# A change to a kernel

A Trainium2 kernel in Tile for eight cores. Each change is traced through the code before it is run; then its result is given, and at the end why.

## The inputs

From the reference program:

~~~python
kernel_name = 'mk_xattn_seq_d2_seqx_r4_04096b'
~~~

The reference program's inputs, by name, type and shape, before any split over the cores:

~~~text
x: bfloat16 [32, 112, 320]
ctx_2048: bfloat16 [32, 375, 512]
fside_S_0: bfloat16 [112]
L0_xattn_Wq: bfloat16 [320, 320]
L0_xattn_Wk: bfloat16 [320, 512]
L0_xattn_Wv: bfloat16 [320, 512]
L0_xattn_Wk_ip: bfloat16 [320, 512]
L0_xattn_Wv_ip: bfloat16 [320, 512]
L0_xattn_Wo: bfloat16 [320, 320]
L0_xattn_bo: bfloat16 [320]
L1_xattn_W_q: bfloat16 [320, 320]
L1_xattn_W_k: bfloat16 [512, 320]
L1_xattn_W_v: bfloat16 [512, 320]
L1_xattn_W_k_ip: bfloat16 [512, 320]
L1_xattn_W_v_ip: bfloat16 [512, 320]
L1_xattn_W_out: bfloat16 [320, 320]
L1_xattn_b_out: bfloat16 [320]
~~~

## The kernel

This version passes the check below. Parts that the changes do not touch are left out, as marked.

~~~python
import ml_dtypes
import numpy as np
from concourse import mybir
import concourse.bass as bass
F32 = mybir.dt.float32
BF = mybir.dt.bfloat16
AF = mybir.ActivationFunctionType
ALU = mybir.AluOpType
AX = mybir.AxisListType
I32 = mybir.dt.int32
SH = ("core_a", "core_b", "hbm")
NB, S, C, T, E, H = 4, 112, 320, 375, 512, 20
TXT0, TXT1 = 77, 371
KP = 400
OFF = (0, 128, 192)
OFFQ = (OFF, (0, 128, 256))
ROWS0 = (128, 128, 119)
ROWS1 = (128, 128, 115)
ROWSU = (128, 128, 116)
LIM0 = (4.0 * 60.0) ** 2
LIM1 = (4.0 * 37.0) ** 2
RK0, RX, RV0, RWO, RL1 = 7500.0, 5400.0, 9500.0, 21000.0, 22500.0
RC = (5800.0, 12800.0, 14300.0, 16500.0)
DUE0 = (38400.0, 20500.0, 69000.0, 101300.0)
DUE1 = (53500.0, 74900.0, 111000.0, 125600.0)
EOFF = (20000.0, 16500.0, 24100.0, 2800.0)
SLACK = 130.0
STICK = 1340.0
LEAVE = 860.0
C1 = 8.0 * float(np.log(2.0))
Z1 = 256.0
def input_shard_spec():
    return {"x": (SH, None, None), "ctx_2048": (SH, None, None)}
def _tables():
    p = np.arange(128)
    k = p % 32
    ident = np.eye(128)
    bones = (p[:, None] // 16 == p[None, :] // 16)
    ipm = [((k >= 16 + 4 * b) & (k < 20 + 4 * b)) * 1.0 for b in range(NB)]
    def strip(cols):
        t = np.zeros((128, 72))
        for c, v in cols.items():
            t[:, c] = v
        return t
    mt = (p < 77) * 1.0
    ss = [strip({31: mt, 32: 1 - mt}), strip({32: 1.0}), strip({31: (p == 115), 39: (p == 115)}), strip({31: 1.0})] + [strip({31: m}) for m in ipm] + \
        [strip({31: p < 115})]
    c = np.arange(32)
    def sel(f):
        return np.concatenate([f(k[:, None], c[None, :], g) for g in range(5)], 1) * 1.0
    s0 = sel(lambda r, c, g: r == 2 * g + c // 16)
    s1 = sel(lambda r, c, g: ((r == g) & (c < 16)) | ((r == 8 + g) & (c >= 16)))
    s4 = sel(lambda r, c, g: (r == g) & (c < 16))
    fx = np.zeros((2 + NB, 128, 32))
    fx[0, :, 8], fx[0, :, 9:] = mt, (1 - mt)[:, None]
    fx[1, :, 9:] = 1.0
    for b in range(NB):
        fx[2 + b, :, 4:] = ipm[b][:, None]
    tb = np.concatenate([ident, bones] + ss + [s0, s1, s4] + list(fx), 1).astype(np.float32).astype(ml_dtypes.bfloat16)
    mA = (p // 16 % 2 == 0) * 1.0
    fl = np.where((k >= 8) & (k < 13), 1e-12, 1.0)
    tf = np.stack([mA, 1 - mA, mt, 1 - mt, fl] + [0.25 * m for m in ipm] + ipm, 1)
    return np.ascontiguousarray(tb), np.ascontiguousarray(tf.astype(np.float32))
def kernel(tc, ins, outs):
    nc = tc.nc
    out = outs[0]
    tb_np, tf_np = _tables()
    tb_d = nc.inline_tensor(tb_np)
    tf_d = nc.inline_tensor(tf_np)
    cx = ins["ctx_2048"][:, :, :].rearrange("b t c -> (b t) c")
    xf = ins["x"][:, :, :].rearrange("b t c -> (b t) c")
    pools = []
    def pool(name, bufs=1, psum=False):
        cm = tc.psum_pool(name=name, bufs=bufs) if psum else tc.sbuf_pool(name=name, bufs=bufs)
        pools.append(cm)
        return cm.__enter__()
    shr = pool("shr", 1)
    fix = pool("fix", 1)
    cst = pool("cst")
    wk = pool("wk", 2)
    vp = pool("vp", 2)
    pp = pool("pp", 16)
    kp0 = pool("kp0", 2)
    prp = pool("prp", 6)
    psc = pool("psc", 1, True)
    pacc = pool("pacc", 1, True)
    pgen = pool("pgen", 4, True)
    def ct(shape, dt, name):
        return cst.tile(shape, dt, name=name)
    tb = ct([128, tb_np.shape[1]], BF, "tb")
    tf = ct([128, tf_np.shape[1]], F32, "tf")
    ident, bones = tb[:, 0:128], tb[:, 128:256]
    def strip(i, first):
        o = 256 + 72 * i + 31 - first
        return tb[:, o:o + 32]
    def fixed(i):
        o = 256 + 72 * 9 + 480 + 32 * i
        return tb[:, o:o + 32]
    def selm(i, g):
        o = 256 + 72 * 9 + 160 * i + 32 * g
        return tb[:, o:o + 32]
    def pair_tile(name):
        return shr.tile([128, 2, 4, C], BF, name=name, tag=name)
# ... lines 104 to 106 left out
    def wload(t, src):
        nc.sync.dma_start(out=t, in_=src[:, :].rearrange("(k p) c -> p k c", p=128))
        return t
    e0, e1, e2, e3 = [pair_tile(f"e{i}") for i in range(4)]
    WkT, WkiT, WvT, WviT = e0[:, 0], e0[:, 1], e1[:, 1], e1[:, 0]
    sp, ac = nc.sync, nc.scalar
    xT = ct([128, 3, 448], BF, "xT")
# ... lines 114 to 118 left out
    def wT(t, src):
        sp.dma_start_transpose(t, src[:, :])
    def ctx_piece(a, b):
        sp.dma_start_transpose(ctxT[:, :, a:b], cx[a:b, :])
    def rows320(q, t, src):
        q.dma_start(out=t[:, 0:2, :], in_=src[0:256, :].rearrange("(k p) c -> p k c", p=128))
        q.dma_start(out=t[0:64, 2, :], in_=src[256:320, :])
# ... lines 126 to 152 left out
    Wout = ct([128, 5, C], BF, "Wout")
# ... lines 154 to 163 left out
    zeros = ct([128, 512], BF, "zeros")
# ... lines 165 to 171 left out
    U = ct([128, NB, 3, TXT1 + 1], BF, "U")
# ... lines 173 to 180 left out
    res = ct([S, NB, C], BF, "res")
    def gen():
        return pgen.tile([128, 512], F32, name="gen")
    cnt = [0]
    def evac(o, i, eng=None):
        if eng is None:
            cnt[0] += 1
            eng = "a" if cnt[0] % 2 else "v"
        if eng == "a":
            nc.scalar.activation(o, i, AF.Copy)
        else:
            nc.vector.tensor_copy(o, i)
    def kproj1(b, mc):
        g = gen()
        m = 64 if mc == 2 else 128
        for kc in range(4):
            nc.tensor.matmul(g[0:m, 0:TXT1], Wk1[:, kc, 128 * mc:128 * mc + m], ctxT[:, kc, b * T:b * T + TXT1],
                             start=kc == 0, stop=kc == 3)
        nc.vector.tensor_copy(KT1[0:m, mc, b, 0:TXT1], g[0:m, 0:TXT1])
    def kproj01(dst, b):
        g = gen()
        for t0, t1, i in ((0, TXT0, 0), (TXT0, T, 1)):
            for kc in range(4):
                nc.tensor.matmul(g[:, t0:t1], Wk01[:, i, kc, :], ctxT[:, kc, b * T + t0:b * T + t1], start=kc == 0, stop=kc == 3)
        nc.vector.tensor_copy(dst[64:128, 2, 0:T], g[64:128, 0:T])
        nc.vector.tensor_copy(KT1[0:64, 2, b, 0:TXT1], g[0:64, 0:TXT1])
    def kproj0(dst, b, mc):
        g = gen()
        for t0, t1, W in ((0, TXT0, WkT), (TXT0, T, WkiT)):
            for kc in range(4):
                nc.tensor.matmul(g[:, t0:t1], W[:, kc, OFF[mc]:OFF[mc] + 128], ctxT[:, kc, b * T + t0:b * T + t1],
                                 start=kc == 0, stop=kc == 3)
        nc.vector.tensor_copy(dst[:, mc, 0:T], g[:, 0:T])
    def vproj(W, b, tk):
        g = gen()
        for kc in range(4):
            a = b * T + tk * 128
            nc.tensor.matmul(g[:, 0:C], ctxT[:, kc, a:a + 128], W[:, kc, :], start=kc == 0, stop=kc == 3)
        return g[:, 0:C].rearrange("p (h d) -> p h d", h=H)
    def lim_a(l, b, K):
        m = wk.tile([128, 3], F32, name="mabs")
        nc.vector.tensor_reduce(m[:], K[:, :, 0:T + l], AX.X, ALU.max, apply_absolute_value=True)
        m2 = wk.tile([128, 4], BF, name="m2")
        nc.vector.tensor_tensor(m2[:, 0:3], m[:], m[:], ALU.mult)
        return m2
    def lim_b(l, b, m2):
        g = gen()
        nc.tensor.matmul(g[:, 0:3], bones, m2[:, 0:3], start=True, stop=True)
        r = thr[l][:, b, :]
        nc.vector.tensor_scalar(r, g[:, 0:3], (1.0 / LIM0, 1.0 / LIM1)[l], 1e-20, ALU.mult, ALU.add)
        nc.vector.reciprocal(r, r)
    def q_a(l, b, W, src):
        g = gen()
        for kcs in ((0, 1), (2,)):
            for mc in range(3):
                for kc in kcs:
                    lo = 64 if kc == 2 else 0
                    nc.tensor.matmul(g[:, mc * S:(mc + 1) * S], W[lo:128, kc, OFFQ[l][mc]:OFFQ[l][mc] + 128],
                                     src[lo:128, kc, b * S:(b + 1) * S], start=mc == 0 and kc == 0, stop=kc == 2, skip_group_check=True)
        gq = g[:, 0:3 * S]
        sq = wk.tile([128, 3 * S], BF, name="sq")
        nc.scalar.activation(sq[:], gq, AF.Square)
        qs = wk.tile([128, 3, 2, S], BF, name="qs")
        for e in range(2):
            nc.scalar.activation(qs[:, :, e, :], gq.rearrange("p (m s) -> p m s", m=3), AF.Copy, scale=tf[:, e:e + 1])
        return sq, qs
    def q_b(l, b, sq, qs):
        qn = gen()
        nc.tensor.matmul(qn[:, 0:3 * S], bones, sq[:], start=True, stop=True)
        qv = qn[:, 0:3 * S].rearrange("p (m s) -> p m s", m=3)
        gt = wk.tile([128, 3, S], BF, name="gt")
        nc.vector.tensor_tensor(gt[:], qv, thr[l][:, b, :].unsqueeze(2).broadcast_to([128, 3, S]), ALU.is_le)
        nc.vector.tensor_tensor(q2[l][:, :, b], qs[:], gt[:].unsqueeze(2).broadcast_to([128, 3, 2, S]), ALU.mult)
        nc.vector.tensor_reduce(qmx[l][:, b, :], qv, AX.X, ALU.max)
    G_MC = (0, 0, 1, 1, 2)
    G_R = ((0, 2, 0, 2, 2), (0, 2, 0, 2, 0))
    GO = ((0, 2, 1, 3, 4), (1, 3, 0, 2, 4))
    class Scores:
        def __init__(self, l):
            self.l = l
        def pair(self, b, blks, K):
            ps = psc.tile([128, 2, 512], F32, name="ps")
            p = pp.tile([128, 2, 2, 224], BF, name="p")
            n = len(blks)
            for s, (g, tk) in enumerate(blks):
                mc, r0 = G_MC[g], G_R[self.l][g]
                for r in range(2):
                    lo = 32 * (r0 + r)
                    nc.tensor.matmul(ps[:, r, s * 224:(s + 1) * 224],
                                     K[lo:lo + 32, mc, tk * 128:(tk + 1) * 128],
                                     q2[self.l][lo:lo + 32, mc, b, :, :], start=True, stop=True)
            src = ps[:, :, 0:224 * n].rearrange("p r (s q) -> p s r q", s=n)
            if self.l:
                nc.scalar.activation(p[:, 0:n], src, AF.Exp, scale=0.25, bias=mC1[:])
            else:
                nc.scalar.activation(p[:, 0:n], src, AF.Exp, scale=0.25)
            return [(k, (p, s)) for s, k in enumerate(blks)]
    mC1 = ct([128, 1], F32, "mC1")
    nc.gpsimd.memset(mC1[:], -C1)
    def pv(acc, c0, blocks, rows, stat, first=None, **kw):
        for tk in range(3):
            p, s = blocks[tk]
            n = rows[tk]
            for j in range(4):
                st = tk == 0 if first is None else (first and tk == 0)
                nc.tensor.matmul(acc[32 * j:32 * j + 32, c0:c0 + S], stat(tk, j)[0:n],
                                 p[0:n, s, j // 2, (j % 2) * S:(j % 2 + 1) * S], start=st, stop=tk == 2,
                                 tile_position=(0, 32 * j), skip_group_check=first is not None)
    def spread(i, F, g, o):
        for j in range(4):
            nc.tensor.matmul(o[32 * j:32 * j + 32], selm(i, g)[32 * j:32 * j + 32], F[32 * j:32 * j + 32, :],
                             start=True, stop=True, tile_position=(32 * j, 32 * j))
    def spread_mul(i, F, dst, other, g0, g1):
        n = (g1 - g0) * S
        gx = gen()
        for g in range(g0, g1):
            spread(i, F, g, gx[:, (g - g0) * S:(g - g0 + 1) * S])
        nc.vector.tensor_tensor(dst[:, g0:g1, :], gx[:, 0:n].rearrange("p (g s) -> p g s", s=S), other[:, g0:g1, :], ALU.mult)
    def rsqrt(x, out, name):
        shp = list(x.shape)
        y = wk.tile(shp, F32, name=name + "y")
        t = wk.tile(shp, F32, name=name + "t")
        nc.vector.tensor_scalar(y[:].bitcast(I32), x.bitcast(I32), -0.5, float(0x5F3759DF), ALU.mult, ALU.add)
        for o in (y[:], out):
            nc.vector.scalar_tensor_tensor(t[:], x, -0.5, y[:], ALU.mult, ALU.mult)
            nc.vector.tensor_tensor(t[:], t[:], y[:], ALU.mult)
            nc.vector.scalar_tensor_tensor(o, t[:], 1.5, y[:], ALU.add, ALU.mult)
    wo_e = shr.tile([128, 3, H, 2, 16], BF, name="wo_e", tag="big")
    nc.gpsimd.memset(wo_n[64:128, 2, :], 0.0)
    for cc in range(3):
        nc.gpsimd.tensor_copy(wo_e[:, cc], wo_n[:, cc].rearrange("p (h d) -> p h d", h=H).unsqueeze(2).broadcast_to([128, H, 2, 16]))
    A_, D_, P_ = "act", "dve", "pool"
    class Step:
        def __init__(self, f, pe, posts, deps, due, gen=0, ps=0, take=(), give=(), mode="m"):
            self.mode = mode
            self.f, self.pe, self.posts, self.deps, self.due = f, pe, posts, list(deps), due
            self.use = [("gen", gen), ("ps", ps)]
            self.take, self.give = take, give
            self.done = None
    steps = []
    def add(f, pe, posts=(), deps=(), due=0.0, **kw):
        st = Step(f, pe, list(posts), deps, due, **kw)
        steps.append(st)
        return st
    def at(t):
        st = Step(None, 0, [], [], 0)
        st.done = t
        return st
    SEQ = [[(g, tk) for g in GO[l] for tk in range(3)] for l in range(2)]
    def score_of(i):
        return sorted({k // 2 for k in range(3 * i, 3 * i + 3)})
    RDY = {"k0": at(RK0), "x": at(RX), "v0": at(RV0), "wo": at(RWO), "l1": at(RL1), "ctx": [at(t) for t in RC]}
    def proj0(b, due, st):
        c = [RDY["ctx"][b]]
        def k(mc):
            if mc == 0:
                st["K"] = kp0.tile([128, 3, KP], BF, name="KT0")
                nc.gpsimd.memset(st["K"][:, :, T:KP], 0.0)
                if b:
                    nc.gpsimd.memset(st["K"][0:64, 2, 0:T], 0.0)
            if b and mc == 2:
                kproj01(st["K"], b)
            else:
                kproj0(st["K"], b, mc)
        def v(i):
            if i == 0:
                st["V"] = vp.tile([128, 3, H, 32], BF, name="V0")
                nc.gpsimd.memset(st["V"][:], 0.0)
                nc.scalar.activation(st["V"][:, 0, :, 0:16], vproj(WvT, b, 0), AF.Copy, scale=tf[:, 2:3])
            elif i == 1:
                nc.scalar.activation(st["V"][:, 0, :, 16:32], vproj(WviT, b, 0), AF.Copy, scale=tf[:, 3:4])
            else:
                nc.scalar.activation(st["V"][:, i - 1, :, 16:32], vproj(WviT, b, i - 1), AF.Copy)
        prev = []
        ks = []
        for mc in range(3):
            both = b > 0 and mc == 2
            ks.append(add(lambda mc=mc: k(mc), 780, [(D_, 480)] * (1 + both), c + [RDY["k0"]] + ks[:1] + [k01_step] * both, due - 6000 + 100 * mc, gen=1, take=("kp0",) if mc == 0 else ()))
        la = add(lambda: st.update(m2=lim_a(0, b, st["K"])), 0, [(D_, 1300), (D_, 150)], ks, due - 4500, take=("m2",))
        lb = add(lambda: lim_b(0, b, st["m2"]), 60, [(D_, 130), (D_, 150)], [la], due - 2500, gen=1, give=("m2",))
        qa = add(lambda: st.update(zip(("sq", "qs"), q_a(0, b, WqT, xT))), 550, [(A_, 340), (A_, 430), (A_, 430)], x_steps[b // 2] + wq_steps, due - 4600, gen=1, take=("sq",))
        st["q"] = add(lambda: q_b(0, b, st["sq"], st["qs"]), 180, [(D_, 440), (D_, 440), (D_, 420)], [lb, qa], due - 2000, gen=1, give=("sq",))
        st["k"] = ks
        st["v"] = []
        for i in range(4):
            st["v"].append(add(lambda i=i: v(i), 660, [(A_, 420)], c + [RDY["v0"]] + st["v"][:1], due - 1500 + 1000 * i, gen=1, take=("vp",) if i == 0 else ()))
    def att0(b, due, st, prev):
        d = {}
        q, V = st["q"], st["v"]
        def s(i):
            d.update(sc0.pair(b, SEQ[0][2 * i:2 * i + 2], st["K"]))
        def v(i):
            if i == 0:
                st["A"] = pacc.tile([128, 512], F32, name="accA")
                st["B"] = pacc.tile([128, 512], F32, name="accB")
                st["pvs"] = wk.tile([128, 5, S], BF, name="pvs")
            g = GO[0][i]
            blk = [d[g, tk] for tk in range(3)]
            pv(st["B"], S, blk, ROWS0, lambda tk, j: fixed(min(tk, 1)) if i == 4 else strip(min(tk, 1), 2 * i), first=i == 0)
            if i == 4:
                pv(st["B"], 0, blk, ROWS0, lambda tk, j: st["V"][:, tk, 4 * g + j, :], first=False)
            else:
                pv(st["A"], i * S, blk, ROWS0, lambda tk, j: st["V"][:, tk, 4 * g + j, :])
        def e1():
            st["F"] = wk.tile([128, S], BF, name="F")
            with nc.allow_low_precision(reason="matmul operand"):
                nc.vector.reciprocal(st["F"][:], st["B"][:, S:2 * S])
            st["o0"] = wk.tile([128, 5, S], BF, name="o0")
        def e1b():
            nc.scalar.activation(st["pvs"][:, 0:4, :], st["A"][:, 0:4 * S].rearrange("p (g s) -> p g s", s=S), AF.Copy)
            nc.scalar.activation(st["pvs"][:, 4, :], st["B"][:, 0:S], AF.Copy)
        def e3():
            gx = gen()
            for cc in range(3):
                for i in range(5):
                    nc.tensor.matmul(gx[:, cc * S:(cc + 1) * S], WoT[:, GO[0][i], OFF[cc]:OFF[cc] + 128], st["o0"][:, i, :],
                                     start=i == 0, stop=i == 4)
            nc.vector.tensor_tensor(x1T[:, :, b * S:(b + 1) * S], gx[:, 0:3 * S].rearrange("p (c s) -> p c s", c=3),
                                    xTb[:, :, b * S:(b + 1) * S], ALU.add)
        S_, V_ = [], []
# ... lines 401 to 407 left out
        f0 = add(e1, 0, [(D_, 850)], [V_[4]], e, take=("ep0",))
        f1 = add(e1b, 0, [(A_, 430), (A_, 170)], [V_[4]], e, give=("acc",))
        f2 = [add(lambda g0=g0, g1=g1: spread_mul(0, st["F"], st["o0"], st["pvs"], g0, g1), 58 * (g1 - g0), [(D_, 130 * (g1 - g0))], [f0, f1], e + 1500, gen=1, mode="t")
              for g0, g1 in ((0, 4), (4, 5))]
        st["x1"] = add(e3, 950, [(D_, 450)], f2 + wo_steps + [xb_step], e + 2000, gen=1, give=("ep0",))
    def x_prep(h, c):
        t = pgen.tile([128, 1024], BF, name="gen")
        for b in range(2):
            nc.tensor.transpose(t[:, b * S:(b + 1) * S], x_n[:, 2 * h + b, OFF[c]:OFF[c] + 128], ident[0:S, 0:S])
        evac(xT[:, c, 2 * h * S:2 * (h + 1) * S], t[:, 0:2 * S])
    def wq_prep(c):
        t = pgen.tile([128, 1024], BF, name="gen")
        for r in range(3):
            nc.tensor.transpose(t[:, 128 * r:128 * r + 128], wq_n[:, r, OFF[c]:OFF[c] + 128], ident)
        evac(WqT[:, c, :], t[:, 0:C])
    def xb_prep():
        for i in range(3):
            nc.gpsimd.tensor_scalar(xTb[:, i, :], xT[:, i, :], bo[:, i:i + 1], None, ALU.add)
    def wo_prep(g):
        t = pgen.tile([128, 1024], BF, name="gen")
        for cc in range(3):
            nc.tensor.transpose(t[:, cc * 128:cc * 128 + 128], wo_e[:, cc, 4 * g:4 * g + 4].rearrange("p h u d -> p (h u d)"), ident)
        evac(WoT[:, g, :], t[:, 0:C])
# ... lines 431 to 439 left out
    def warm(n):
        g = gen()
        for i in range(n):
            nc.tensor.matmul(g[:, 0:512], zeros[:, 0:128], zeros[:], start=i == 0, stop=i == n - 1)
    def rn_prep():
        sqS = wk.tile([128, 4, NB, 4], BF, name="sqS")
        ipc = ctxT[:, :, 0:1500].rearrange("p k (b t) -> p k b t", b=NB)[:, :, :, TXT1:T]
        nc.vector.tensor_tensor(sqS[:], ipc, ipc, ALU.mult)
        gn = gen()
        for kc in range(4):
            nc.tensor.matmul(gn[:, 0:16], ones128[:], sqS[:, kc].rearrange("p b t -> p (b t)"), start=kc == 0, stop=kc == 3)
        nm = wk.tile([128, 16], F32, name="nm")
        nc.vector.tensor_scalar(nm[:], gn[:, 0:16], 1e-24, None, ALU.max)
        nr = wk.tile([128, 16], F32, name="nr")
        rsqrt(nm[:], nr[:], "nm")
        nc.vector.tensor_scalar(rn[:], nr[:], 0.5, None, ALU.mult)
    def ctxS_prep():
        nc.gpsimd.memset(ctxS[:], 0.0)
        nc.gpsimd.memset(Vip[:, C:C + 16], 0.0)
        for kc in range(4):
            src = ctxT[:, kc, 0:1500].rearrange("p (b t) -> p b t", b=NB)[:, :, TXT1:T].unsqueeze(1).broadcast_to([128, 4, NB, 4])
            nc.gpsimd.tensor_copy(ctxS[:, kc, :, 16:32].rearrange("p j (b t) -> p j b t", b=NB), src)
    def vip_prep():
        g = gen()
        for kc in range(4):
            nc.tensor.matmul(g[:, 0:C], ctxS[:, kc].rearrange("p j c -> p (j c)"), Wvi1[:, kc, :], start=kc == 0, stop=kc == 3)
        nc.scalar.activation(Vip[:, 0:C], g[:, 0:C], AF.Copy)
    def kip_proj():
        g = gen()
        for mc in range(3):
            m = 64 if mc == 2 else 128
            for kc in range(4):
                nc.tensor.matmul(g[0:m, 16 * mc:16 * mc + 16], Wki1[:, kc, 128 * mc:128 * mc + m],
                                 ctxT[:, kc, 0:1500].rearrange("p (b t) -> p b t", b=NB)[:, :, TXT1:T], start=kc == 0, stop=kc == 3)
            nc.vector.tensor_copy(KT1[0:m, mc, :, TXT1 + 1:T + 1], g[0:m, 16 * mc:16 * mc + 16].rearrange("p (b t) -> p b t", b=NB))
    def k01_prep():
        for i, W in enumerate((WkT, WkiT)):
            nc.gpsimd.tensor_copy(Wk01[:, i, :, 0:64], Wk1[:, :, 256:320])
            nc.gpsimd.tensor_copy(Wk01[:, i, :, 64:128], W[:, :, 256:320])
    def proj1(b, due, st, st0):
        c = [RDY["ctx"][b], RDY["l1"]]
        def gram(k):
# ... lines 482 to 491 left out
            nc.gpsimd.tensor_tensor(V1[:, b, k, :, 16 + 4 * b:20 + 4 * b], Gip[:, b, k, :].unsqueeze(1).broadcast_to([128, H, 4]),
                                    rn[:, 4 * b:4 * b + 4].unsqueeze(1).broadcast_to([128, H, 4]), ALU.mult)
        ks = [add(lambda mc=mc: kproj1(b, mc), 770, [(D_, 480)], c, due - 9000 + 100 * mc, gen=1) for mc in range(2 if b else 3)]
        ks += [st0["k"][2]] if b else []
        la = add(lambda: st.update(m2=lim_a(1, b, KT1[:, :, b])), 0, [(D_, 1300), (D_, 150)], ks + [kip_step], due - 5500, take=("m2",))
        lb = add(lambda: lim_b(1, b, st["m2"]), 60, [(D_, 130), (D_, 150)], [la], due - 4000, gen=1, give=("m2",))
        qa = add(lambda: st.update(zip(("sq", "qs"), q_a(1, b, Wq1, x1T))), 550, [(A_, 340), (A_, 430), (A_, 430)], [st0["x1"], RDY["l1"]], due - 4600, gen=1, take=("sq",))
        st["q"] = add(lambda: q_b(1, b, st["sq"], st["qs"]), 180, [(D_, 440), (D_, 440), (D_, 420)], [lb, qa], due - 2500, gen=1, give=("sq",))
        st["v"] = [add(lambda i=i: nc.scalar.activation(V1[:, b, i, :, 0:16], vproj(Wv1, b, i), AF.Copy), 660, [(A_, 420)], c, due - 4000 + 300 * i, gen=1)
                   for i in range(3)]
        st["u"] = [add(lambda k=k: gram(k), 2.05 * (T - 128 * k), [(D_, 200), (D_, 330 - 130 * k), (P_, 400)], c + [rn_step], due - 3500 + 300 * k, gen=1)
                   for k in range(3)]
    def att1(b, due, st, last):
        d = {}
        pr = {}
        def s(i):
            d.update(sc1.pair(b, SEQ[1][2 * i:2 * i + 2], KT1[:, :, b]))
        def v(i):
            if i == 0:
                st["A"] = pacc.tile([128, 512], F32, name="accA")
                st["B"] = pacc.tile([128, 512], F32, name="accB")
                st["pvs"] = wk.tile([128, 5, S], BF, name="pvs")
            g = GO[1][i]
            blk = [d[g, tk] for tk in range(3)]
            if i == 4:
                pv(st["B"], 0, blk, ROWS1, lambda tk, j: V1[:, b, tk, 4 * g + j, :], first=False)
            else:
                pv(st["A"], i * S, blk, ROWS1, lambda tk, j: V1[:, b, tk, 4 * g + j, :])
        def u(i, m):
            g = GO[1][i]
            n = ROWSU[m]
            up = gen()
            for k in range(m + 1):
                p, sl = d[g, k]
                kn = ROWS1[k]
                nc.tensor.matmul(up[0:n, 0:448], U[0:kn, b, k, m * 128:m * 128 + n],
                                 p[0:kn, sl].rearrange("p r q -> p (r q)"), start=k == 0, stop=k == m)
            p, sl = d[g, m]
            t = prp.tile([128, 1, 2, 224], BF, name="pr")
            nc.vector.tensor_tensor(t[0:n, 0], up[0:n, 0:448].rearrange("p (r q) -> p r q", r=2), p[0:n, sl], ALU.mult)
            pr[i, m] = (t, 0)
        def n(i):
            pv(st["B"], 2 * S, [pr[i, m] for m in range(3)], ROWSU, lambda tk, j: strip(8 if tk == 2 else 3, 8 + i), first=i == 0)
            t = pr[i, 2][0]
            for j in range(4):
                nc.tensor.matmul(st["B"][32 * j:32 * j + 32, S:2 * S], strip(2, i)[0:ROWSU[2]], t[0:ROWSU[2], 0, j // 2, (j % 2) * S:(j % 2 + 1) * S],
                                 start=False, stop=True, tile_position=(0, 32 * j), skip_group_check=True)
        def e1():
            zz = wk.tile([128, S], F32, name="zz")
            nc.scalar.activation(zz[:], st["B"][:, S:2 * S], AF.Square, scale=tf[:, 4:5])
            nc.vector.tensor_tensor(zz[:], st["B"][:, 2 * S:3 * S], zz[:], ALU.max)
            st["F"] = wk.tile([128, S], BF, name="F")
            rsqrt(zz[:], st["F"][:], "zr")
            for nm in ("ob", "fu", "pe", "pm", "nu", "o1"):
                st[nm] = wk.tile([128, 5, S], BF, name=nm)
        def e1b():
            nc.scalar.activation(st["pvs"][:, 0:4, :], st["A"][:, 0:4 * S].rearrange("p (g s) -> p g s", s=S), AF.Copy)
            nc.scalar.activation(st["pvs"][:, 4, :], st["B"][:, 0:S], AF.Copy)
        def e3(i0, i1):
            gx = gen()
            for i in range(i0, i1):
                mc, r0 = G_MC[GO[1][i]], G_R[1][GO[1][i]]
                for j in range(4):
                    lo = 32 * (r0 + j // 2)
                    nc.tensor.matmul(gx[32 * j:32 * j + 32, (i - i0) * S:(i - i0 + 1) * S], KT1[lo:lo + 32, mc, b, TXT1 - 15 - 4 * b:TXT1 + 17 - 4 * b],
                                     q2[1][lo:lo + 32, mc, b, j % 2, :], start=True, stop=True, tile_position=(lo, 32 * j))
            w = (i1 - i0) * S
            nc.vector.scalar_tensor_tensor(st["fu"][:, i0:i1, :].rearrange("p g s -> p (g s)"), gx[:, 0:w], tf[:, 5 + b:6 + b],
                                           st["ob"][:, i0:i1, :].rearrange("p g s -> p (g s)"), ALU.mult, ALU.add)
            nc.scalar.activation(st["pe"][:, i0:i1, :], st["fu"][:, i0:i1, :], AF.Exp, scale=tf[:, 9 + b:10 + b])
            nc.vector.scalar_tensor_tensor(st["pm"][:, i0:i1, :], st["pe"][:, i0:i1, :], tf[:, 9 + b:10 + b],
                                           mbc[:].unsqueeze(1).broadcast_to([128, i1 - i0, S]), ALU.mult, ALU.mult)
        def e4():
            z4 = gen()
            for g in range(5):
                for j in range(4):
                    w = fixed(2 + b) if g == 4 else strip(4 + b, g)
                    nc.tensor.matmul(z4[32 * j:32 * j + 32, 0:S], w[32 * j:32 * j + 32], st["pe"][32 * j:32 * j + 32, g, :],
                                     start=g == 0, stop=g == 4, tile_position=(32 * j, 32 * j))
            st["F4"] = wk.tile([128, S], BF, name="F4")
            with nc.allow_low_precision(reason="matmul operand"):
                nc.vector.reciprocal(st["F4"][:], z4[:, 0:S])
        def e5(g0, g1):
            gi = gen()
            for g in range(g0, g1):
                for j in range(4):
                    h = 4 * GO[1][g] + j
                    nc.tensor.matmul(gi[32 * j:32 * j + 32, (g - g0) * S:(g - g0 + 1) * S], Vip[32 * j:32 * j + 32, 16 * h:16 * h + 32],
                                     st["pm"][32 * j:32 * j + 32, g, :], start=True, stop=True, tile_position=(32 * j, 32 * j))
            w = (g1 - g0) * S
            nc.scalar.activation(st["nu"][:, g0:g1, :], gi[:, 0:w].rearrange("p (g s) -> p g s", s=S), AF.Copy)
        def e5b(g0, g1):
            spread_mul(2, st["F4"], st["o1"], st["nu"], g0, g1)
            if not last:
                nc.vector.tensor_tensor(st["o1"][:, g0:g1, :], st["o1"][:, g0:g1, :], st["ob"][:, g0:g1, :], ALU.add)
        def e6a():
            st["go"] = gen()
            for kc in range(3):
                w = 64 if kc == 2 else 128
                nc.tensor.matmul(st["go"][0:S, kc * 128:kc * 128 + w], x1T[:, kc, b * S:(b + 1) * S], ident[:, 128 - w:128],
                                 start=kc == 0, stop=False, skip_group_check=True)
            nc.tensor.matmul(st["go"][0:S, 0:C], one_row[:], bout[:], start=False, stop=False, skip_group_check=True)
            for g in range(5 if last else 0):
                nc.tensor.matmul(st["go"][0:S, 0:C], st["ob"][:, g, :], Wout[:, GO[1][g], :], start=False, stop=False, skip_group_check=True)
        def e6b():
            ov = st["go"][0:S, 0:C]
            for g in range(5):
                nc.tensor.matmul(ov, st["o1"][:, g, :], Wout[:, GO[1][g], :], start=False, stop=g == 4, skip_group_check=True)
            nc.scalar.activation(res[:, b, :], ov, AF.Copy)
        S_, V_, N_ = [], [], []
        for i in range(8):
            S_.append(add(lambda i=i: s(i), 230, [(A_, 830 if i < 7 else 480)], [st["q"]], due + 1900 * i, ps=1, take=("pp",), mode="s"))
        for i in range(5):
            sc = [S_[k] for k in score_of(i)]
            V_.append(add(lambda i=i: v(i), 175, [], sc + st["v"] + st["u"] + V_[-1:] + (N_[:1] if i == 4 else []), due + 3000 + 3200 * i, mode="v", take=("acc",) if i == 0 else ()))
            U_ = [add(lambda i=i, m=m: u(i, m), 235 * (m + 1), [(D_, 560)], sc + st["u"], due + 3300 + 3200 * i + 500 * m, gen=1, take=("prp",)) for m in range(3)]
            N_.append(add(lambda i=i: n(i), 230, [], U_ + N_[-1:] + V_[:1], due + 6500 + 3200 * i, mode="v", give=("prp",) * 3 + (("pp",) * 8 if i == 4 else ())))
        e = due + EOFF[b]
        f0 = add(e1, 0, [(A_, 200), (D_, 300), (D_, 250)] + [(D_, 300)] * 6, [N_[4], V_[4]], e, take=("ep1",))
        f1 = add(e1b, 0, [(A_, 430), (A_, 170)], [N_[4], V_[4]], e, give=("acc",))
        G2 = ((0, 4), (4, 5))
        f2 = [add(lambda g0=g0, g1=g1: spread_mul(1, st["F"], st["ob"], st["pvs"], g0, g1), 58 * (g1 - g0), [(D_, 130 * (g1 - g0))], [f0, f1], e + 1000, gen=1, mode="t")
              for g0, g1 in G2]
        f3 = [add(lambda i0=i0, i1=i1: e3(i0, i1), 60 * (i1 - i0), [(D_, 70 + 117 * (i1 - i0)), (A_, 190 + 95 * (i1 - i0)), (D_, 70 + 117 * (i1 - i0))], f2, e + 2000, gen=1, mode="t")
              for i0, i1 in ((0, 2), (2, 5))]
        f4 = add(e4, 290, [(D_, 850)], f3, e + 3000, gen=1, mode="t")
        f5 = [add(lambda g0=g0, g1=g1: e5(g0, g1), 58 * (g1 - g0), [(A_, 100 + 95 * (g1 - g0))], f3 + [vip_step], e + 3100, gen=1, mode="t") for g0, g1 in G2]
        f6 = [add(lambda g0=g0, g1=g1: e5b(g0, g1), 58 * (g1 - g0), [(D_, (130 if last else 200) * (g1 - g0) + (0 if last else 60))], f5 + [f4], e + 4000, gen=1, mode="t")
              for g0, g1 in G2]
        f7 = add(e6a, 1350 if last else 520, [], f2, e + 3200 if last else e + 5500, take=("go",))
        st["out"] = add(e6b, 830, [(A_, 330)], f6 + [f7], e + 6000, give=("ep1", "go"))
    flag_i = fix.tile([1, 1], mybir.dt.int32, name="flag_i")
    allf = fix.tile([1, 8, 16], BF, name="allf")
    myf = fix.tile([1, 16], BF, name="myf")
    def flags():
        fl = wk.tile([128, 2, NB, 3], F32, name="fl")
        for l in range(2):
            nc.vector.tensor_tensor(fl[:, l], qmx[l][:], thr[l][:], ALU.is_gt)
        fr = wk.tile([128, 1], F32, name="fr")
        nc.vector.tensor_reduce(fr[:], fl[:].rearrange("p l b m -> p (l b m)"), AX.X, ALU.max)
        fb = wk.tile([128, 1], BF, name="fb")
        nc.vector.tensor_copy(fb[:], fr[:])
        g = gen()
        nc.tensor.matmul(g[0:1, 0:128], fb[:], ident, start=True, stop=True)
        nc.vector.tensor_reduce(fr[0:1], g[0:1, 0:128], AX.X, ALU.max)
        nc.vector.tensor_copy(myf[:], fr[0:1].broadcast_to([1, 16]))
    def flags_send():
        with tc.collective(replica_groups=[list(range(8))], shared_outs=[allf[:]], sems=1) as cc:
            (recv,) = cc.sems
            cc.remote_dma_broadcast_einops(allf[:], myf[:], remote_sem=recv, repeat="R p f -> S p R f")
            cc.wait_inc(recv, 16, acquire=[allf[:]])
        fr = wk.tile([1, 1], F32, name="fs")
        nc.vector.tensor_reduce(fr[:], allf[:].rearrange("p r f -> p (r f)"), AX.X, ALU.max)
        nc.vector.tensor_copy(flag_i[:], fr[:])
    wo_steps = [add(lambda g=g: wo_prep(g), 220, [((A_, 400), (D_, 380))[g % 2]], [RDY["wo"]], DUE0[0] + 11000, gen=1) for g in range(5)]
    rn_step = add(rn_prep, 60, [(D_, 2500)], [RDY["ctx"][3]], DUE1[0] - 9000, gen=1)
    kip_step = add(kip_proj, 400, [(D_, 300)], [RDY["ctx"][3], RDY["l1"]], DUE1[0] - 9000, gen=1)
    cs_step = add(ctxS_prep, 0, [(P_, 3000)], [RDY["ctx"][3]], DUE1[0] - 5000)
    k01_step = add(k01_prep, 0, [(P_, 1500)], [RDY["l1"]], DUE0[1] - 9000)
    x_steps = [[add(lambda h=h, c=c: x_prep(h, c), 150, [((A_, 350), (D_, 300))[c % 2]], [RDY["x"]], (-6000.0, 6000.0)[h] + DUE0[0], gen=1) for c in range(3)]
               for h in range(2)]
    wq_steps = [add(lambda c=c: wq_prep(c), 270, [((D_, 400), (A_, 450))[c % 2]], [RDY["x"]], DUE0[0] - 5500, gen=1) for c in range(3)]
    xb_step = add(xb_prep, 0, [(P_, 4200)], x_steps[0] + x_steps[1] + [RDY["wo"]], DUE0[0] + 6500)
    vip_step = add(vip_prep, 660, [(A_, 420)], [cs_step, RDY["l1"]], DUE1[0] + 8000, gen=1)
    s0 = [{} for _ in range(NB)]
    s1 = [{} for _ in range(NB)]
# ... lines 658 to 660 left out
    for b in range(NB):
        proj1(b, DUE1[b], s1[b], s0[b])
        att1(b, DUE1[b], s1[b], b == NB - 1)
    add(flags, 60, [(D_, 700)], [s0[b]["q"] for b in range(NB)] + [s1[b]["q"] for b in range(NB)], DUE1[3] + 9000, gen=1)
    def plan(steps):
        clk = {"pe": 0.0, A_: 0.0, D_: 0.0, P_: 0.0}
        bank = {"gen": [0.0] * 4, "ps": [0.0]}
        tok = {"acc": [0.0], "kp0": [0.0] * 2, "vp": [0.0] * 2, "prp": [0.0] * 6, "pp": [0.0] * 16, "sq": [0.0] * 2, "m2": [0.0] * 2, "ep0": [0.0], "ep1": [0.0] * 2, "go": [0.0]}
        order, mode = [], ""
        users = {}
        left = {}
        ready = []
        for st in steps:
            open_ = {id(x): x for x in st.deps if x.done is None}
            left[id(st)] = len(open_)
            for x in open_:
                users.setdefault(x, []).append(st)
            if not open_:
                ready.append(st)
        while ready:
            best = None
            for st in ready:
                r = max([clk["pe"] if st.pe else 0.0] + [x.done + 110 for x in st.deps])
                ok = True
                for t in set(st.take):
                    k = st.take.count(t)
                    ok = ok and len(tok[t]) >= k
                    if ok:
                        r = max(r, sorted(tok[t])[k - 1])
                if not ok:
                    continue
                for k, n in st.use:
                    if n:
                        r = max(r, sorted(bank[k])[n - 1])
                key = (max(r, clk["pe"] + SLACK), st.due - (STICK if st.mode == mode else LEAVE if mode != "m" and st.mode != "m" else 0) * (st.pe > 0))
                if best is None or key < best[0]:
                    best = (key, r, st)
            assert best, "no step can run"
            _, r, st = best
            ready.remove(st)
            order.append(st)
            t = r + st.pe
            if st.pe:
                t += 109 if st.mode != mode else 0
                mode = st.mode
            if st.pe:
                clk["pe"] = t
            for t_ in st.take:
                tok[t_].remove(min(tok[t_]))
            for e, c in st.posts:
                t = max(t + 110, clk[e]) + c
                clk[e] = t
            st.done = t
            for k, n in st.use:
                for _ in range(n):
                    bank[k].remove(min(bank[k]))
                    bank[k].append(t + 110)
            for t_ in st.give:
                tok[t_].append(t)
            for u in users.get(id(st), []):
                left[id(u)] -= 1
                if not left[id(u)]:
                    ready.append(u)
        assert len(order) == len(steps)
        return order
    with tc.manual_schedule(engines={mybir.EngineType.PE}):
        warm(11)
        for st in plan(steps):
            st.f()
    every = [shr.tile([S, 8, C], BF, name=f"every{b}", tag=f"e{b}") for b in range(NB)]
    def send(src, b):
        with tc.collective(replica_groups=[list(range(8))], shared_outs=[every[b][:]], sems=1) as cc:
            (recv,) = cc.sems
            cc.remote_dma_broadcast_einops(every[b][:], src[:, b, :], remote_sem=recv, repeat="R p f -> S p R f")
            cc.wait_inc(recv, 16, acquire=[every[b][:]])
        nc.sync.dma_start(out=out[:, :, :].rearrange("(r b) s c -> b s r c", b=NB)[b], in_=every[b][:])
    flags_send()
    for b in range(NB):
        send(res, b)
    for cm in reversed(pools[2:]):
        cm.__exit__(None, None, None)
# ... lines 742 to 746 left out
def exact_path(tc, ins, send, tb_d, tf_d):
    nc = tc.nc
    pools = []
    def pool(name, bufs=1, psum=False):
        cm = tc.psum_pool(name=name, bufs=bufs) if psum else tc.sbuf_pool(name=name, bufs=bufs)
        pools.append(cm)
        return cm.__enter__()
    cst = pool("x_cst")
    wk = pool("x_wk", 2)
    ps = pool("x_ps", 2, True)
    def ct(shape, name, dt=BF):
        return cst.tile(shape, dt, name="x_" + name)
    def wt(shape, name, dt=BF):
        return wk.tile(shape, dt, name="x_" + name)
    def bank(name="x_g", dt=F32):
        return ps.tile([128, 512], F32, name=name) if dt == F32 else ps.tile([128, 1024], BF, name=name)
# ... lines 763 to 770 left out
    def chunks(n):
        return [(k, min(128, n - 128 * k)) for k in range((n + 127) // 128)]
    def load(t, src, n):
        for k, m in chunks(n):
            nc.sync.dma_start(out=t[0:m, k, :], in_=src[128 * k:128 * k + m, :])
        return t
    def transposed(dst, src, r, c):
        for kr, m in chunks(r):
            for kc, n in chunks(c):
                t = bank("x_t", BF)
                nc.tensor.transpose(t[0:n, 0:m], src[0:m, kr, kc * 128:kc * 128 + n], ident[0:m, 0:m])
                nc.vector.tensor_copy(dst[0:n, kc, kr * 128:kr * 128 + m], t[0:n, 0:m])
        return dst
    def w_t(name):
        r, c = ins[name].shape
        nat = wk.tile([128, 3, E], BF, name="x_nat")
        load(nat[:, :, 0:c], ins[name], r)
        return transposed(ct([128, (c + 127) // 128, r], name), nat, r, c)
    def w_n(name):
        r, c = ins[name].shape
        return load(ct([128, (r + 127) // 128, c], name), ins[name], r)
    def row(name):
        t = ct([1, C], name)
        nc.sync.dma_start(out=t[:], in_=ins[name][:].unsqueeze(0))
        return t
# ... lines 796 to 799 left out
    res = ct([S, NB, C], "res")
    def mm(o, lhs, rhs, n):
        cs = chunks(n)
        for k, m in cs:
            nc.tensor.matmul(o, lhs(k, m), rhs(k, m), start=k == 0, stop=k == cs[-1][0])
    def head(W, act, h, n, t0, t1, name):
        g = bank()
        mm(g[0:16, 0:t1 - t0], lambda k, m: W[0:m, k, 16 * h:16 * h + 16], lambda k, m: act[0:m, k, t0:t1], n)
        o = wt([16, T], name)
        nc.vector.tensor_copy(o[:, 0:t1 - t0], g[0:16, 0:t1 - t0])
        return o[:, 0:t1 - t0]
    def natural(W, actT, t0, t1, name):
        o = wt([128, 3, C], name)
        for k, m in chunks(t1 - t0):
            g = bank()
            mm(g[0:m, 0:C], lambda kc, mc: actT[0:mc, kc, t0 + 128 * k:t0 + 128 * k + m], lambda kc, mc: W[0:mc, kc, :], E)
            nc.vector.tensor_copy(o[0:m, k, :], g[0:m, 0:C])
        return o
    def softmax(s, n, scale):
        mx = wt([S, 1], "mx", F32)
        nc.vector.tensor_reduce(mx[:], s, AX.X, ALU.max)
        nc.vector.tensor_scalar(mx[:], mx[:], -scale, None, ALU.mult)
        e = wt([S, T], "e", F32)
        z = wt([S, 1], "z", F32)
        nc.scalar.activation(e[:, 0:n], s, AF.Exp, scale=scale, bias=mx[:], accum_out=z[:])
        nc.vector.reciprocal(z[:], z[:])
        p = wt([S, 1, 384], "p")
        nc.vector.tensor_scalar(p[:, 0, 0:n], e[:, 0:n], z[:], None, ALU.mult)
        return p, transposed(wt([128, 3, S], "pT"), p, S, n)
    def finish_layer(o, W, bias, resid, dst):
        ob = wt([128, 1, C], "ob")
        nc.vector.tensor_copy(ob[0:S, 0], o)
        oT = transposed(wt([128, 3, S], "oT"), ob, S, C)
        g = bank()
        for k, m in chunks(C):
            nc.tensor.matmul(g[0:S, 0:C], oT[0:m, k, :], W[0:m, k, :], start=k == 0, stop=False)
        nc.tensor.matmul(g[0:S, 0:C], ones[:], bias[:], start=False, stop=True)
        nc.vector.tensor_tensor(dst, g[0:S, 0:C], resid, ALU.add)
    for b in range(NB):
# ... lines 839 to 860 left out
        V = natural(W1["v"], cT, 0, TXT1, "va")
# ... lines 862 to 872 left out
        G = wt([128, 3, 4], "G")
# ... lines 874 to 913 left out
~~~

## The check

Each version is built for the chip and then run in the instruction-level simulator with its race detector on. The run must end, and the outputs must be finite and agree with the reference within bounds. A version can fail by a data race, a semaphore race, a deadlock, NaN or inf, wrong values, a read of memory that it has not written, or a refusal by the build. The simulator fills memory that was never written with NaN and refuses most reads of bytes that still belong to an earlier tile. Tile gives a tile its slot at its first write; tiles of one tag take their slots in the order in which the code first writes them, while other ready work may be reordered; a deadlock over slots is found when the kernel is built.

## Change 1, to the kernel above

~~~diff
--- before.py
+++ after.py
@@ -27,6 +27,7 @@
 SLACK = 130.0
 STICK = 1340.0
 LEAVE = 860.0
+HOFF = 3000.0
 C1 = 8.0 * float(np.log(2.0))
 Z1 = 256.0
 def input_shard_spec():
@@ -51,11 +52,13 @@
     s0 = sel(lambda r, c, g: r == 2 * g + c // 16)
     s1 = sel(lambda r, c, g: ((r == g) & (c < 16)) | ((r == 8 + g) & (c >= 16)))
     s4 = sel(lambda r, c, g: (r == g) & (c < 16))
-    fx = np.zeros((2 + NB, 128, 32))
+    fx = np.zeros((4 + NB, 128, 32))
     fx[0, :, 8], fx[0, :, 9:] = mt, (1 - mt)[:, None]
     fx[1, :, 9:] = 1.0
     for b in range(NB):
         fx[2 + b, :, 4:] = ipm[b][:, None]
+    fx[2 + NB, :, 2:] = ipm[NB - 1][:, None]
+    fx[3 + NB, :, :4] = ipm[NB - 1][:, None]
     tb = np.concatenate([ident, bones] + ss + [s0, s1, s4] + list(fx), 1).astype(np.float32).astype(ml_dtypes.bfloat16)
     mA = (p // 16 % 2 == 0) * 1.0
     fl = np.where((k >= 8) & (k < 13), 1e-12, 1.0)
@@ -311,8 +314,8 @@
         nc.gpsimd.tensor_copy(wo_e[:, cc], wo_n[:, cc].rearrange("p (h d) -> p h d", h=H).unsqueeze(2).broadcast_to([128, H, 2, 16]))
     A_, D_, P_ = "act", "dve", "pool"
     class Step:
-        def __init__(self, f, pe, posts, deps, due, gen=0, ps=0, take=(), give=(), mode="m"):
-            self.mode = mode
+        def __init__(self, f, pe, posts, deps, due, gen=0, ps=0, take=(), give=(), mode="m", hold=0):
+            self.mode, self.hold = mode, hold
             self.f, self.pe, self.posts, self.deps, self.due = f, pe, posts, list(deps), due
             self.use = [("gen", gen), ("ps", ps)]
             self.take, self.give = take, give
@@ -536,17 +539,21 @@
             for j in range(4):
                 nc.tensor.matmul(st["B"][32 * j:32 * j + 32, S:2 * S], strip(2, i)[0:ROWSU[2]], t[0:ROWSU[2], 0, j // 2, (j % 2) * S:(j % 2 + 1) * S],
                                  start=False, stop=True, tile_position=(0, 32 * j), skip_group_check=True)
-        def e1():
-            zz = wk.tile([128, S], F32, name="zz")
+        def e1a(h):
+            zz = st["zz", h] = wk.tile([128, S], F32, name=f"zz{h}")
             nc.scalar.activation(zz[:], st["B"][:, S:2 * S], AF.Square, scale=tf[:, 4:5])
             nc.vector.tensor_tensor(zz[:], st["B"][:, 2 * S:3 * S], zz[:], ALU.max)
-            st["F"] = wk.tile([128, S], BF, name="F")
-            rsqrt(zz[:], st["F"][:], "zr")
+        def e1(h):
+            st["F", h] = wk.tile([128, S], BF, name=f"F{h}")
+            rsqrt(st["zz", h][:], st["F", h][:], f"zr{h}")
             for nm in ("ob", "fu", "pe", "pm", "nu", "o1"):
-                st[nm] = wk.tile([128, 5, S], BF, name=nm)
-        def e1b():
-            nc.scalar.activation(st["pvs"][:, 0:4, :], st["A"][:, 0:4 * S].rearrange("p (g s) -> p g s", s=S), AF.Copy)
-            nc.scalar.activation(st["pvs"][:, 4, :], st["B"][:, 0:S], AF.Copy)
+                if h == 0:
+                    st[nm] = wk.tile([128, 5, S], BF, name=nm)
+        def e1b(g0, g1):
+            m = min(g1, 4)
+            nc.scalar.activation(st["pvs"][:, g0:m, :], st["A"][:, g0 * S:m * S].rearrange("p (g s) -> p g s", s=S), AF.Copy)
+            if g1 == 5:
+                nc.scalar.activation(st["pvs"][:, 4, :], st["B"][:, 0:S], AF.Copy)
         def e3(i0, i1):
             gx = gen()
             for i in range(i0, i1):
@@ -561,16 +568,16 @@
             nc.scalar.activation(st["pe"][:, i0:i1, :], st["fu"][:, i0:i1, :], AF.Exp, scale=tf[:, 9 + b:10 + b])
             nc.vector.scalar_tensor_tensor(st["pm"][:, i0:i1, :], st["pe"][:, i0:i1, :], tf[:, 9 + b:10 + b],
                                            mbc[:].unsqueeze(1).broadcast_to([128, i1 - i0, S]), ALU.mult, ALU.mult)
-        def e4():
+        def e4(h, g0, g1):
             z4 = gen()
-            for g in range(5):
+            for g in range(g0, g1):
                 for j in range(4):
-                    w = fixed(2 + b) if g == 4 else strip(4 + b, g)
+                    w = fixed(2 + b) if g == 4 else fixed(2 + NB) if g == g1 - 1 else fixed(3 + NB) if g == g0 > 0 else strip(4 + b, g)
                     nc.tensor.matmul(z4[32 * j:32 * j + 32, 0:S], w[32 * j:32 * j + 32], st["pe"][32 * j:32 * j + 32, g, :],
-                                     start=g == 0, stop=g == 4, tile_position=(32 * j, 32 * j))
-            st["F4"] = wk.tile([128, S], BF, name="F4")
+                                     start=g == g0, stop=g == g1 - 1, tile_position=(32 * j, 32 * j))
+            st["F4", h] = wk.tile([128, S], BF, name=f"F4{h}")
             with nc.allow_low_precision(reason="matmul operand"):
-                nc.vector.reciprocal(st["F4"][:], z4[:, 0:S])
+                nc.vector.reciprocal(st["F4", h][:], z4[:, 0:S])
         def e5(g0, g1):
             gi = gen()
             for g in range(g0, g1):
@@ -580,8 +587,8 @@
                                      st["pm"][32 * j:32 * j + 32, g, :], start=True, stop=True, tile_position=(32 * j, 32 * j))
             w = (g1 - g0) * S
             nc.scalar.activation(st["nu"][:, g0:g1, :], gi[:, 0:w].rearrange("p (g s) -> p g s", s=S), AF.Copy)
-        def e5b(g0, g1):
-            spread_mul(2, st["F4"], st["o1"], st["nu"], g0, g1)
+        def e5b(h, g0, g1):
+            spread_mul(2, st["F4", h], st["o1"], st["nu"], g0, g1)
             if not last:
                 nc.vector.tensor_tensor(st["o1"][:, g0:g1, :], st["o1"][:, g0:g1, :], st["ob"][:, g0:g1, :], ALU.add)
         def e6a():
@@ -591,35 +598,45 @@
                 nc.tensor.matmul(st["go"][0:S, kc * 128:kc * 128 + w], x1T[:, kc, b * S:(b + 1) * S], ident[:, 128 - w:128],
                                  start=kc == 0, stop=False, skip_group_check=True)
             nc.tensor.matmul(st["go"][0:S, 0:C], one_row[:], bout[:], start=False, stop=False, skip_group_check=True)
-            for g in range(5 if last else 0):
-                nc.tensor.matmul(st["go"][0:S, 0:C], st["ob"][:, g, :], Wout[:, GO[1][g], :], start=False, stop=False, skip_group_check=True)
-        def e6b():
+        def e6(nm, g0, g1, end):
             ov = st["go"][0:S, 0:C]
-            for g in range(5):
-                nc.tensor.matmul(ov, st["o1"][:, g, :], Wout[:, GO[1][g], :], start=False, stop=g == 4, skip_group_check=True)
-            nc.scalar.activation(res[:, b, :], ov, AF.Copy)
+            for g in range(g0, g1):
+                nc.tensor.matmul(ov, st[nm][:, g, :], Wout[:, GO[1][g], :], start=False, stop=end and g == 4, skip_group_check=True)
+            if end:
+                nc.scalar.activation(res[:, b, :], ov, AF.Copy)
         S_, V_, N_ = [], [], []
+        halves = ((0, 3), (3, 5)) if last else ((0, 5),)
+        fa = []
+        e = due + EOFF[b]
         for i in range(8):
             S_.append(add(lambda i=i: s(i), 230, [(A_, 830 if i < 7 else 480)], [st["q"]], due + 1900 * i, ps=1, take=("pp",), mode="s"))
         for i in range(5):
             sc = [S_[k] for k in score_of(i)]
             V_.append(add(lambda i=i: v(i), 175, [], sc + st["v"] + st["u"] + V_[-1:] + (N_[:1] if i == 4 else []), due + 3000 + 3200 * i, mode="v", take=("acc",) if i == 0 else ()))
             U_ = [add(lambda i=i, m=m: u(i, m), 235 * (m + 1), [(D_, 560)], sc + st["u"], due + 3300 + 3200 * i + 500 * m, gen=1, take=("prp",)) for m in range(3)]
-            N_.append(add(lambda i=i: n(i), 230, [], U_ + N_[-1:] + V_[:1], due + 6500 + 3200 * i, mode="v", give=("prp",) * 3 + (("pp",) * 8 if i == 4 else ())))
-        e = due + EOFF[b]
-        f0 = add(e1, 0, [(A_, 200), (D_, 300), (D_, 250)] + [(D_, 300)] * 6, [N_[4], V_[4]], e, take=("ep1",))
-        f1 = add(e1b, 0, [(A_, 430), (A_, 170)], [N_[4], V_[4]], e, give=("acc",))
-        G2 = ((0, 4), (4, 5))
-        f2 = [add(lambda g0=g0, g1=g1: spread_mul(1, st["F"], st["ob"], st["pvs"], g0, g1), 58 * (g1 - g0), [(D_, 130 * (g1 - g0))], [f0, f1], e + 1000, gen=1, mode="t")
-              for g0, g1 in G2]
-        f3 = [add(lambda i0=i0, i1=i1: e3(i0, i1), 60 * (i1 - i0), [(D_, 70 + 117 * (i1 - i0)), (A_, 190 + 95 * (i1 - i0)), (D_, 70 + 117 * (i1 - i0))], f2, e + 2000, gen=1, mode="t")
-              for i0, i1 in ((0, 2), (2, 5))]
-        f4 = add(e4, 290, [(D_, 850)], f3, e + 3000, gen=1, mode="t")
-        f5 = [add(lambda g0=g0, g1=g1: e5(g0, g1), 58 * (g1 - g0), [(A_, 100 + 95 * (g1 - g0))], f3 + [vip_step], e + 3100, gen=1, mode="t") for g0, g1 in G2]
-        f6 = [add(lambda g0=g0, g1=g1: e5b(g0, g1), 58 * (g1 - g0), [(D_, (130 if last else 200) * (g1 - g0) + (0 if last else 60))], f5 + [f4], e + 4000, gen=1, mode="t")
-              for g0, g1 in G2]
-        f7 = add(e6a, 1350 if last else 520, [], f2, e + 3200 if last else e + 5500, take=("go",))
-        st["out"] = add(e6b, 830, [(A_, 330)], f6 + [f7], e + 6000, give=("ep1", "go"))
+            N_.append(add(lambda i=i: n(i), 230, [], U_ + N_[-1:] + V_[:1] + fa, due + 6500 + 3200 * i, mode="v", give=("prp",) * 3 + (("pp",) * 8 if i == 4 else ())))
+            if len(fa) < len(halves) and halves[len(fa)][1] == i + 1:
+                h = len(fa)
+                fa.append(add(lambda h=h: e1a(h), 0, [(A_, 200), (D_, 300)], [N_[-1]], e + HOFF * h, take=("ep1",) if h == 0 else ()))
+        f7 = add(e6a, 520, [], [st["q"], fa[0]], e + (0 if last else 5500), take=("go",), hold=1)
+        for h, (lo, hi) in enumerate(halves):
+            end = hi == 5
+            G2 = ((lo, hi),) if last else ((0, 4), (4, 5))
+            eh = e + HOFF * h
+            fb = add(lambda h=h: e1(h), 0, [(D_, 250)] + [(D_, 300)] * 6, [fa[h]], eh)
+            f1 = add(lambda lo=lo, hi=hi: e1b(lo, hi), 0, [(A_, 80 * (min(hi, 4) - lo) + 110)] + [(A_, 170)] * end, [V_[hi - 1], N_[hi - 1]], eh, give=("acc",) * end)
+            f2 = [add(lambda h=h, g0=g0, g1=g1: spread_mul(1, st["F", h], st["ob"], st["pvs"], g0, g1), 58 * (g1 - g0), [(D_, 130 * (g1 - g0))], [fb, f1], eh + 1000, gen=1, mode="t")
+                  for g0, g1 in G2]
+            f3 = [add(lambda i0=i0, i1=i1: e3(i0, i1), 60 * (i1 - i0), [(D_, 70 + 117 * (i1 - i0)), (A_, 190 + 95 * (i1 - i0)), (D_, 70 + 117 * (i1 - i0))], f2, eh + 2000, gen=1, mode="t")
+                  for i0, i1 in (((lo, hi),) if last else ((0, 2), (2, 5)))]
+            f4 = add(lambda h=h, lo=lo, hi=hi: e4(h, lo, hi), 58 * (hi - lo), [(D_, 850)], f3, eh + 3000, gen=1, mode="t")
+            f5 = [add(lambda g0=g0, g1=g1: e5(g0, g1), 58 * (g1 - g0), [(A_, 100 + 95 * (g1 - g0))], f3 + [vip_step], eh + 3100, gen=1, mode="t") for g0, g1 in G2]
+            f6 = [add(lambda h=h, g0=g0, g1=g1: e5b(h, g0, g1), 58 * (g1 - g0), [(D_, (130 if last else 200) * (g1 - g0) + (0 if last else 60))], f5 + [f4], eh + 4000, gen=1, mode="t")
+                  for g0, g1 in G2]
+            if last:
+                f7 = add(lambda lo=lo, hi=hi: e6("ob", lo, hi, False), 166 * (hi - lo), [], f2 + [f7], eh + 3200)
+            f7 = add(lambda lo=lo, hi=hi, end=end: e6("o1", lo, hi, end), 166 * (hi - lo), [(A_, 330)] * end, f6 + [f7], eh + 6000, give=("ep1", "go") * end, hold=-1 * end)
+        st["out"] = f7
     flag_i = fix.tile([1, 1], mybir.dt.int32, name="flag_i")
     allf = fix.tile([1, 8, 16], BF, name="allf")
     myf = fix.tile([1, 16], BF, name="myf")
@@ -717,6 +734,10 @@
                     bank[k].append(t + 110)
             for t_ in st.give:
                 tok[t_].append(t)
+            if st.hold > 0:
+                bank["gen"].remove(min(bank["gen"]))
+            if st.hold < 0:
+                bank["gen"].append(t + 110)
             for u in users.get(id(st), []):
                 left[id(u)] -= 1
                 if not left[id(u)]:
~~~

### Trace

1. The hunks in order.
 - Constants: adds `HOFF`, a planner time.
 - `_tables`: `fx` grows from 6 to 8 blocks, so `tb` gains 64 columns.
 - `Step`: gains `hold`.
 - `e1` is split into `e1a(h)` (reads accB columns S:3S, writes `zz{h}`) and `e1(h)` (writes `F{h}`). `e1b(g0, g1)` copies accA/accB slices to `pvs`.
 - `e4(h, g0, g1)` sums a range of groups into its own `z4` bank and writes `F4{h}`. `e5b` takes `h`.
 - `e6a` loses its `ob` products; `e6(nm, g0, g1, end)` adds products into `go`.
 - Step wiring: `halves = ((0, 3), (3, 5))` for the last batch, `fa` enters the deps of later `N_`, and `G2` and the `e3` ranges become `(lo, hi)` when `last`.
 - `plan`: `hold` removes and returns one `gen` bank.

2. Table. `fixed(i)` starts at 256 + 648 + 480 + 32i, and the new blocks are appended, so `fixed(2 + NB)` = block 6 and `fixed(3 + NB)` = block 7. Block 6 sets columns 2 and up, block 7 columns 0 to 3, both with `ipm[3]`. Only b = 3 reaches them, since other batches have range (0, 5), where g = 4 takes `fixed(2 + b)` and g = 0 fails `g0 > 0`.

3. `e4` by hand, b = 3. Half 0: g = 0 strip row 0, g = 1 strip row 1, g = 2 block 6, filling rows 2..31. Half 1: g = 3 block 7 fills rows 0..3, g = 4 `fixed(5)` fills rows 4..31. Every row has a positive sum, so the reciprocal is finite. Row g holds group g's sum, which is what `selm(2, g)` picks. This is correct.

4. Does `e1a(0)` read rows that are unfinished or unwritten? `n(0)` has `first=i == 0`, so its first matmul in each quadrant overwrites all 32 rows of columns 2S:3S. `strip(2, 0)` then lands on clear bits in S:2S and overwrites there. So the bytes exist. After `n(2)`, rows 0..2 and 8..10 are complete; rows 3, 4, 11 and 12 are zero. On zero, `rsqrt` starts from the bit pattern 0x5F3759DF, about 1.3e19; both rounds multiply by 1.5, giving about 3e19, finite in bf16. `selm(1, g)` holds zeros on those rows, and 0 times a finite number is 0. Rows 13..31 end the same way. No NaN arises.

5. Is the mid-accumulation read ordered? `N_` adds `+ fa` to its deps, so `n(3)` is issued after `e1a(0)` is traced, and Tile orders a write by one engine against reads of the same PSUM bank by others. The Trainium skill's PSUM page says hardware permits a synchronised read of a partial sum, and the read changes no written-bit, so `n(3)` still accumulates. `e1b(0, 3)` reads accA columns 0:3S after V_[2]; V_[3] starts a fresh group at 3S. A start clears bits, not data, so 0:3S survives.

6. `go`: `e6a` starts the bank once, at kc = 0. `e6("ob", 0, 3)`, `e6("o1", 0, 3)`, `e6("ob", 3, 5)` and `e6("o1", 3, 5)` are chained through `f7`, with start False and the stop at g = 4 of the final one. For other batches only `o1` is added, and `e5b` has already added `ob`. The sum is complete.

7. Can `go` starve `gen`? It now lives across many gens of the last batch. Slots come from a free pool, leaving three, each freed by an ACT or DVE reader. In `plan`, `tok["go"]` is one, so at most one bank is removed and `sorted(bank[k])[0]` exists. If b = 3 takes `go` before b = 2, b = 2 merely finishes later: it holds one of two `ep1` tokens, and b = 3 already holds the other. `N_[3]` waits on `fa[0]`, which needs `ep1`; the other batches' holders past that point need no `acc` or `prp`. No cycle shows in the printed steps.

8. Tags: `zz{h}`, `F{h}`, `F4{h}` and `zr{h}` each have two slots. Growth is about 4 KiB per partition; the total cannot be formed because allocations are left out. Each tile is written by `e1a`, `e1` or `e4` before its reader, through `fa`, `fb` and `f4`.

9. `e3`. The last batch's ranges were (0, 2) and (2, 5); now they are (0, 3) and (3, 5). The matmul uses `tile_position=(lo, 32 * j)` with `lo = 32 * (r0 + j // 2)` and `r0 = G_R[1][GO[1][i]]`. `GO[1]` = (1, 3, 0, 2, 4) and `G_R[1]` = (0, 2, 0, 2, 0). So i = 0 (g 1) has r0 = 2, i = 1 (g 3) has r0 = 2, i = 2 (g 0) has r0 = 0, i = 3 (g 2) has r0 = 0, i = 4 (g 4) has r0 = 0.
 - Old call (0, 2): r0 = 2 throughout. Old call (2, 5): r0 = 0 throughout. Each `gx` quadrant saw one row tile.
 - New call (0, 3), one `gx = gen()` bank: i = 1, j = 0 runs at tile (64, 0) into partitions 0..31, columns 112:224; i = 2, j = 0 runs at tile (0, 0) into the same partitions, columns 224:336. Likewise j = 2 goes from row tile 96 to row tile 32, both into partitions 64..95.

10. Does anything order those two writes? Both are TensorE matmuls in one loop, with no read of `gx` between them. Tile gives two TensorE instructions queue order only, which is not enough across row tiles. The Trainium skill's tensor-engine page says tiles at different row groups run concurrently, starting about 4 ns apart. Its PSUM page says different row tiles may not access one bank at once, and that two writes from different row tiles into one bank × quadrant were measured to raise a collision at 4 or more columns; here there are 112. Between i = 1, j = 0 and i = 2, j = 0 stand only three small matmuls on other column tiles, and no wait.

11. Could the same pattern be harmless elsewhere? `spread` and `e4` use (32j, 32j), so each quadrant has one row tile. In `pair`, the two blocks of a score pair straddle groups only at positions 2/3 and 8/9: for layer 1, groups 1 and 3 (r0 = 2 both) and 0 and 2 (r0 = 0 both). Each bank there keeps one row tile, so `pair` offers no instance of the mix. New `e3(3, 5)` has r0 = 0 throughout and is clean.

12. Other new ranges: `spread_mul` at (0, 3) and (3, 5) and `e5` likewise use diagonal tiles and at most 3·112 columns. The operands keep the earlier engines and memories; `e1b(3, 5)` has m = 4, a single group from accA.

13. Weighing: the arithmetic of the halves, the partial-sum read and the slot plan close. The fault is in `e3(0, 3)` for b = 3: row tiles 64 and 0 (and 96 and 32) write one PSUM bank × quadrant with nothing ordering them. It is issued on every schedule, since it sits inside one step. The forecast is a PSUM bank conflict reported as a data race.

Verdict before the run: it fails with a data race (chance of passing: 7 in 100).

### Result

The version failed with a data race.

~~~text
concourse.bass_interp.WorkerRaceCondition: Worker process crashed during simulation: 1 (exit code 1), 2 (exit code 1), 3 (exit code 1), 4 (exit code 1), 5 (exit code 1), 6 (exit code 1), 7 (exit code 1), 8 (exit code 1)
Worker 1 raised bass_rust.PsumBankConflict: PSUM bank conflict (core 0): PE WRITE(gen_3494) and the earlier PE WRITE(gen_3494) both use PSUM bank 4, partitions 0-31, and nothing orders them: the earlier instruction is PE instruction #4572 and engine PE is only synchronized with PE instructions through #4520. PSUM collision: two Tensor Engine matmuls from different row tiles (stationary operands at SBUF partitions 64 and 0, tiling mode 32x32) write the same PSUM bank quadrant (partitions 0-31 and 0-31) without ordering. The PE array runs different row tiles of one tiling mode concurrently; on t [cut]
Prior Instruction I-3499 :  PE Matmult out=[dt.float32@gen_3494_set+112:[[512, 32], [1, 112]]] in=[dt.bfloat16@q2_1_200_set+173600:[[2688, 32], [1, 112]], dt.bfloat16@KT1_187_set+310344:[[4800, 32], [1, 32]]] start_tensor_calc=True stop_tensor_calc=True tile_size=(32, 32) tile_position=(64, 0) ldweights=False  layer=timed_kernel
Current Instruction I-3503 :  PE Matmult out=[dt.float32@gen_3494_set+224:[[512, 32], [1, 112]]] in=[dt.bfloat16@q2_1_200_set+672:[[2688, 32], [1, 112]], dt.bfloat16@KT1_187_set+1544:[[4800, 32], [1, 32]]] start_tensor_calc=True stop_tensor_calc=True tile_size=(32, 32) tile_position=(0, 0) ldweights=False  layer=timed_kernel
Prior Instruction Traceback:
File "kernel.py", line 750, in kernel
st.f()
File "kernel.py", line 630, in <lambda>
f3 = [add(lambda i0=i0, i1=i1: e3(i0, i1), 60 * (i1 - i0), [(D_, 70 + 117 * (i1 - i0)), (A_, 190 + 95 * (i1 - i0)), (D_, 70 + 117 * (i1 - i0))], f2, eh + 2000, gen=1, mode="t")
File "kernel.py", line 563,
~~~

## Trying a fix

Steps 9 and 10 found it: the writes at columns +112 and +224 of gen_3494, tile positions (64, 0) and (0, 0), are group positions 1 and 2 at j = 0 inside `e3(0, 3)`. The repair gives each row-tile pair its own `gx`, so position 2 gets its own call.

~~~diff
--- before.py
+++ after.py
@@ -629,5 +629,5 @@
                   for g0, g1 in G2]
             f3 = [add(lambda i0=i0, i1=i1: e3(i0, i1), 60 * (i1 - i0), [(D_, 70 + 117 * (i1 - i0)), (A_, 190 + 95 * (i1 - i0)), (D_, 70 + 117 * (i1 - i0))], f2, eh + 2000, gen=1, mode="t")
-                  for i0, i1 in (((lo, hi),) if last else ((0, 2), (2, 5)))]
+                  for i0, i1 in ((((0, 2), (2, 3)), ((3, 5),))[h] if last else ((0, 2), (2, 5)))]
             f4 = add(lambda h=h, lo=lo, hi=hi: e4(h, lo, hi), 58 * (hi - lo), [(D_, 850)], f3, eh + 3000, gen=1, mode="t")
             f5 = [add(lambda g0=g0, g1=g1: e5(g0, g1), 58 * (g1 - g0), [(A_, 100 + 95 * (g1 - g0))], f3 + [vip_step], eh + 3100, gen=1, mode="t") for g0, g1 in G2]
~~~

In calls (0, 2), (2, 3) and (3, 5), r0 is 2, 0 and 0, so each `gx` quadrant has one row tile. Together they cover the five positions once, and `f4` and `f5` wait for every call. One more `gen` is taken while `go` holds a bank, but it is freed by its DVE reader. What remains is a fault hidden behind this one, such as the unprinted load of the two new `tb` blocks; that is a modest risk. Chance of passing: 86 in 100.

The patched version passed the check.

The pass confirms that the build accepts the extra `gen` tile and that nothing else in the changed half steps fails the check; the patched version was not run on a chip. The patch cures the fault: the two row tiles no longer meet in one bank. It keeps both halves, and gives up only the single `e3` call for the first one. The forecast's "`f4` and `f5` wait for every call" holds only per half: those of the first half wait for calls (0, 2) and (2, 3), those of the second for (3, 5).

## Why change 1 failed

The deciding rule is on the Trainium skill's PSUM page: different row tiles must not write one bank quadrant at the same time, and software has to keep them apart. TensorE's queue order alone does not do that, because matmuls of different row tiles run concurrently. Before the change the ranges (0, 2) and (2, 5) protected these lines, since each had a single r0 and its own `gx`.

A chip would be harmed: the PSUM page reports error 1004 for such writes at four or more columns; here there are 112.

The trace in hindsight. Steps 9 and 10 decided it, and step 11 holds on a recount: with three blocks per group and pairs starting at even positions, the pair 2/3 of layer 1 spans groups 1 and 3, and 8/9 spans groups 0 and 2, each with one r0.

Step 8 left the total space open because allocations are left out, and step 7 rested partly on left-out wiring. The failing run had reached the simulation, so the build had accepted the space and the slots, but it stopped at the conflict. The patched version ran to the end, so its `go` sums agree with the reference within bounds.

To carry over. When a change regroups loop iterations that write one PSUM bank, list each matmul's row tile from the index tables and check that no bank quadrant receives two row tiles of one tiling mode without a wait or an explicit drain between them.
